# A change to a kernel

A Trainium2 kernel in raw Bass. Each change is traced through the code before it is run; then its result is given, and at the end why.

## The inputs

From the reference program:

~~~python
kernel_name = 'mk_seq_postln_d1_jaxref_r8_f053d9'
~~~

The reference program's inputs, by name, type and shape:

~~~text
L0_attn_q: float32 [4, 512, 128]
L0_attn_Wq: float32 [128, 128]
L0_attn_Wk: float32 [128, 128]
L0_attn_Wv: float32 [128, 128]
L0_attn_Wo: float32 [128, 128]
L0_attn_bo: float32 [128]
L0_ffn_Wqkv: float32 [6, 128, 3072]
L0_ffn_q_scale: float32 [6, 64]
L0_ffn_k_scale: float32 [6, 64]
L0_ffn_Wo: float32 [6, 1024, 128]
L0_ffn_ln_g: float32 [6, 128]
L0_ffn_ln_b: float32 [6, 128]
L0_ffn_W1: float32 [6, 128, 682]
L0_ffn_b1: float32 [6, 682]
L0_ffn_W2: float32 [6, 341, 128]
L0_ffn_b2: float32 [6, 128]
~~~

## The kernel

This version passes the check below. Parts that the changes do not touch are left out, as marked.

~~~python
from contextlib import ExitStack
import numpy as np
import concourse.bass as bass
from concourse import mybir
F32 = mybir.dt.float32
BF16 = mybir.dt.bfloat16
F16 = mybir.dt.float16
U16 = mybir.dt.uint16
ALU = mybir.AluOpType
ACT = mybir.ActivationFunctionType
AX = mybir.AxisListType
P = 128
B, L, C = 4, 512, 128
TPB = L // P
# ... lines 15 to 23 left out
HEADS, DH = 16, 64
INNER = HEADS * DH
PAIRS = HEADS // 2
WIN = 32
WPT = P // WIN
FF = int(C * 4 * 2 / 3)
FCH = -(-FF // P)
BIAS = 2 * FF + FCH * P
FFN_COLS = BIAS + 2 * FCH + 3
STAGED = 3
GH = 4
GROUPS = HEADS // GH
UNITS = DEPTH * B
QUARTERS = UNITS * GROUPS
LAG_FF = 7
STEPS_ALL = QUARTERS + 9
def alibi_attention(nc, args, state, first_weights):
    x, eye, wqkvT, woT, bo, q_const, k_const, relu_const, slope_const = args
    x_shift, x1_tok, ident, identb, halfneg, eps = state
    with ExitStack() as ctx:
# ... lines 44 to 66 left out
        prob = sb("a_prob", [P, 2, 4, L])
# ... lines 68 to 83 left out
        turnq_mm, turnk_mm, qT_ok, kT_ok, p1_mm, max_ok, m_ok, m_mm, mT_ok, mrow_ok = map(
            sem, ["a_turnq_mm", "a_turnk_mm", "a_qT_ok", "a_kT_ok", "a_p1_mm", "a_max_ok", "a_m_ok", "a_m_mm",
                  "a_mT_ok", "a_mrow_ok"])
        sT_mm, exp_ok, o_mm, oT_ok, back_mm, rden_ok, o_ok, oc_mm, oc_ok, y_mm = map(
# ... lines 88 to 97 left out
        def run(batch, eng, tail):
# ... lines 99 to 102 left out
            if tail is not None:
# ... lines 104 to 108 left out
        def _(sp):
# ... lines 110 to 113 left out
            sp.dma_start(bo_sb[:], bo.broadcast_to([P, C])).then_inc(loaded, 16)
# ... lines 115 to 118 left out
            for to, weights, arrived in first_weights:
                sp.dma_start(to, weights).then_inc(arrived, 16)
# ... lines 121 to 129 left out
        def _(pe):
            def first_pass(b, g, units):
                for unit in units:
                    i, h, u = unit // 4, 4 * g + unit % 4, 16 * g + unit
                    upto(pe, max_ok, b, 64, u - 1)
# ... lines 135 to 155 left out
            def scores(b, g, j, half):
                if j == 0 and half == 0:
                    pe.wait_ge(mrow_ok, (b * 4 + g + 1) * 48)
                u = 8 * g + 2 * j + half
                upto(pe, exp_ok, b, 32, u - 1)
                for n in range(2):
                    h = 4 * g + 2 * half + n
                    out = sT_bank[:, 2 * half + n, :]
                    pe.matmul(out, kT[:, h, j * P:(j + 1) * P], qT[:, h, :], start=True, stop=True)
                    for piece in range(SLOPE_PARTS[h]):
                        last = pe.matmul(out[:, j * P:(j + 1) * P], relu_sb[:, 1, :], slope_sb[:, h, piece, :],
                                         start=False, stop=True, skip_group_check=True)
                last.then_inc(sT_mm, 1)
            def weigh(b, g, j):
                upto(pe, exp_ok, b, 32, 8 * g + 2 * j + 2)
                if j == 0:
                    upto(pe, oT_ok, b, 4, g)
                for n in range(4):
                    last = pe.matmul(o_bank[32 * n:32 * n + 32, :], v_ext[:, j, 4 * g + n, :],
                                     prob[:, j % 2, n, :], start=(j == 0), stop=(j == TPB - 1),
# ... lines 176 to 199 left out
            def turn(b, n):
                if n == 0:
                    upto(pe, split_ok, b, 2, 2)
                    upto(pe, max_ok, b, 64, 0)
                for tok, bank, mm, ok in ((q_tok, max_bank[0], turnq_mm, qT_ok), (k_tok, max_bank[1], turnk_mm, kT_ok)):
                    upto(pe, ok, b, 4, n)
                    for k in range(2):
                        p = 2 * n + k
                        for t in range(TPB):
                            last = pe.matmul(bank[:].bitcast(BF16)[:, (4 * k + t) * P:(4 * k + t + 1) * P],
# ... lines 210 to 218 left out
            def project_out(b):
                upto(pe, oc_ok, b, 1, 1)
                for t in range(TPB):
                    last = pe.matmul(misc[:, t, :], ocT[:, t, :], wo_sb[:], start=True, stop=True)
                last.then_inc(y_mm, 1)
# ... lines 224 to 229 left out
            def tail(b):
                turn_back(b, 3)
                turn_outputs(b)
                project_out(b)
                turn_x1(b)
            def batch(b, behind, ahead):
# ... lines 236 to 248 left out
                if behind:
                    project_out(b - 1)
# ... lines 251 to 253 left out
                for half in range(2):
                    scores(b, 0, 0, half)
# ... lines 256 to 258 left out
                for g in range(4):
                    for j in range(3):
                        for half in range(2):
                            if g < 3:
                                first_pass(b, g + 1, range(4 * j + 4 + 2 * half, 4 * j + 6 + 2 * half))
                            scores(b, g, j + 1, half)
# ... lines 265 to 276 left out
                    if g < 3:
                        for half in range(2):
                            scores(b, g + 1, 0, half)
# ... lines 280 to 285 left out
        def _(act):
            def copy(out, in_):
                return act.activation(out, in_, ACT.Copy)
            def turned_x(b):
# ... lines 290 to 292 left out
                copy(xT[:, b % 2], misc[:]).then_inc(xT_ok, 1)
            def projections(b):
                act.wait_ge(qkv_mm, b + 1)
                copy(qkv[:, b * TPB:b * TPB + 2, :], sT_bank[:, 0:2, 0:3 * C]).then_inc(qkv_ok, 1)
            def tail(b):
                upto(act, oc_mm, b, 1, 1)
                upto(act, y_mm, b, 1, 0)
                copy(ocT[:], misc[:]).then_inc(oc_ok, 1)
            def batch(b, behind, ahead):
# ... lines 302 to 304 left out
                copy(v_ext[:, :, :, 0:AD], qkv[:, bass.ds(b * TPB, TPB), 2 * C:3 * C].rearrange(
                    "p t (h d) -> p t h d", d=AD)).then_inc(v_ok, 1)
                upto(act, m_mm, b, 4, 1)
                copy(mT[:], turned_maxima).then_inc(mT_ok, 1)
                for g in range(4):
                    for j in range(TPB):
                        for half in range(2):
# ... lines 312 to 314 left out
                            act.activation(prob[:, j % 2, 2 * half:2 * half + 2, :],
                                           sT_bank[:, 2 * half:2 * half + 2, :], ACT.Exp).then_inc(exp_ok, 1)
                    if g < 3:
                        upto(act, m_mm, b, 4, g + 2)
                        copy(mT[:], turned_maxima).then_inc(mT_ok, 1)
                    upto(act, o_mm, b, 16, 4 * g + 4)
                    upto(act, back_mm, b, 4, g)
                    copy(oT[:], o_bank[:]).then_inc(oT_ok, 1)
# ... lines 323 to 331 left out
        def _(pool):
# ... lines 333 to 340 left out
            def times(out, in_, n):
                ones = factor[:, n:n + 1].unsqueeze(2).unsqueeze(3).broadcast_to([P, TPB, AH, AD])
                return pool.tensor_tensor(out, in_, ones, ALU.mult)
# ... lines 344 to 363 left out
            def tail(b):
                upto(pool, mv_ok, b, 1, 1)
                upto(pool, x1_ok, b, 1, 0)
                pool.tensor_tensor(rstd[:], mv[:, :, 1], eps[:, 0:TPB], ALU.add).then_inc(eps_ok, 1)
# ... lines 368 to 379 left out
        def _(dve):
            def maxima(b, g, units):
                for unit in units:
# ... lines 383 to 386 left out
                    dve.tensor_reduce(negmax[:, unit // 4, unit % 4:unit % 4 + 1], max_bank[u % 2][:], AX.X, ALU.max,
                                      negate=True).then_inc(max_ok, 1)
            def split_maxima(b, g):
                upto(dve, max_ok, b, 64, 16 * g + 16)
# ... lines 391 to 399 left out
            def divide(b, g):
# ... lines 401 to 407 left out
                dve.tensor_tensor(o_tok[:, :, 4 * g:4 * g + 4, :], src[:, :, :, 0:AD],
                                  rden[:].unsqueeze(3).broadcast_to([P, TPB, 4, AD]), ALU.mult).then_inc(o_ok, 1)
# ... lines 410 to 412 left out
            def turned(b, n):
                for turned_to, bank, mm, ok in ((qT, max_bank[0], turnq_mm, qT_ok), (kT, max_bank[1], turnk_mm, kT_ok)):
                    upto(dve, mm, b, 4, n + 1)
                    for a in range(2):
                        src = bank[64 * a:64 * a + 64, :].bitcast(BF16).rearrange("p (k l) -> p k l", k=2)
                        last = dve.tensor_copy(turned_to[0:64, 4 * n + a:4 * n + a + 3:2, :], src)
                    last.then_inc(ok, 1)
            def statistics(b):
                upto(dve, y_mm, b, 1, 1)
                dve.tensor_tensor(total[:], misc[:], rows(b), ALU.add).then_inc(sum_ok, 1)
                upto(dve, sum_ok, b, 1, 1)
                dve.tensor_tensor(total[:], total[:], bo_sb[:].unsqueeze(1).broadcast_to([P, TPB, C]),
                                  ALU.add).then_inc(res_ok, 1)
# ... lines 426 to 435 left out
            def normalize(b):
                upto(dve, rstd_ok, b, 1, 1)
                upto(dve, x1T_mm, b, 1, 0)
                for t in range(TPB):
                    last = dve.tensor_scalar(x1[:, t, :], total[:, t, :], mv[:, t, 0:1], rstd[:, t:t + 1],
                                             ALU.subtract, ALU.mult)
                last.then_inc(x1_ok, 1)
                upto(dve, x1_ok, b, 1, 1)
                dve.tensor_scalar(rows(b), x1[:], 1.0, None, ALU.mult)
# ... lines 445 to 494 left out
def value_half(wv_in, k, wqkv, layer, a):
    to = wv_in[:, k].rearrange("p (q a d) -> p a q d", a=2, d=DH)[:, a]
    at = 2 * INNER + a * (INNER // 2)
    return to, wqkv[layer][:, at:at + INNER // 2].rearrange("p (q d) -> p q d", d=DH)
# ... lines 499 to 553 left out
def projection_block(wqk, wqkv, layer, part, half):
    to = wqk[:, layer % 2, part, half, :].rearrange("p (h d) -> p h d", d=DH // 2)
    columns = wqkv[layer][:, part * INNER:(part + 1) * INNER].rearrange("p (h g d) -> p g h d", g=2, d=DH // 2)
    return to, columns[:, half]
def local_layers(nc, args, state, held):
# ... lines 559 to 561 left out
    with ExitStack() as ctx:
# ... lines 563 to 568 left out
        w1_sb, w2_sb = ffn_sb[:, 0:2 * FF], ffn_sb[:, 2 * FF:2 * FF + FCH * P]
        b_lin, b_gate = (ffn_sb[:, BIAS + FCH * k:BIAS + FCH * (k + 1)] for k in range(2))
# ... lines 571 to 573 left out
        mask_sb = sb("mask_sb", [P, 8, 2 * WIN])
        tiny = sb("tiny", [P, 1])
        same_head = sb("same_head", [P, P])
        pick_head = sb("pick_head", [P, GH])
# ... lines 578 to 581 left out
        rq = sb("rq", [P, 2, TPB * GH])
        rq8 = sb("rq8", [P, 2, TPB * GH])
        pk = sb("pk", [P, 4, L])
        pq = sb("pq", [P, 4, L])
        kfin = sb("kfin", [P, 2, L])
        qfin = sb("qfin", [P, 2, L])
        qpair = sb("qpair", [P, 2, L])
        kpad = sb("kpad", [P, 2, 2, WIN + L])
        s_in = sb("s_in", [P, 2, TPB * GH, 2 * WIN])
        s_max = sb("s_max", [P, TPB * GH])
        lower = sb("lower", [P, 2, TPB * GH])
        prob = sb("prob", [P, 2, TPB * GH, 2 * WIN])
        den = sb("den", [P, TPB * GH])
        rden = sb("rden", [P, TPB * GH])
        pT = sb("pT", [P, 2, 2, TPB * GH, WIN])
        zT = sb("zT", [P, 2, WPT, TPB, GH, WIN])
# ... lines 598 to 604 left out
        hid = sb("hid", [P, FCH, L])
        bank_a = ps("bank_a", [P, 2, L])
        bank_z = ps("bank_z", [P, WPT, L])
        bank_y = ps("bank_y", [P, L])
        bank_f = ps("bank_f", [P, L])
        const_in, const_ok, prev_zero, kpad_zero = map(sem, ["const_in", "const_ok", "prev_zero", "kpad_zero"])
        k_mm, q_mm, sumk_mm, sumq_mm, s_mm, z_mm, y_mm = map(
            sem, ["k_mm", "q_mm", "sumk_mm", "sumq_mm", "s_mm", "z_mm", "y_mm"])
        xk_mm, xt_mm, xnT_mm, gate_mm, lin_mm, ff_mm = map(
            sem, ["xk_mm", "xt_mm", "xnT_mm", "gate_mm", "lin_mm", "ff_mm"])
        sqk_ok, sqq_ok, lnk_ok, rk_ok, lnq_ok, rq_ok, exp_ok, z01_ok, z23_ok, xk_ok, xnT_ok, gelu_ok = map(
            sem, ["sqk_ok", "sqq_ok", "lnk_ok", "rk_ok", "lnq_ok", "rq_ok", "exp_ok", "z01_ok", "z23_ok", "xk_ok",
                  "xnT_ok", "gelu_ok"])
        sqk0_ok, sqq0_ok, pk2_ok, pq2_ok = map(sem, ["sqk0_ok", "sqq0_ok", "pk2_ok", "pq2_ok"])
        pk_ok, pq_ok, floor_ok, den_ok, rden_ok, pT_ok, mask_ok, max_ok, rq8_ok, lower_ok = map(
            sem, ["pk_ok", "pq_ok", "floor_ok", "den_ok", "rden_ok", "pT_ok", "mask_ok", "max_ok", "rq8_ok", "lower_ok"])
        xa_ok, xf_ok, bn_ok, mv_ok, xn_ok, hid_ok = map(sem, ["xa_ok", "xf_ok", "bn_ok", "mv_ok", "xn_ok", "hid_ok"])
        sumk_ok, sumq_ok, rotk_ok, kfin_ok, qfin_ok, pn_ok, eps_ok, rstd_ok = map(
            sem, ["sumk_ok", "sumq_ok", "rotk_ok", "kfin_ok", "qfin_ok", "pn_ok", "eps_ok", "rstd_ok"])
        kpad_in, qpair_in, prev_in = sem("kpad_in"), sem("qpair_in"), sem("prev_in")
        def after(eng, s, n, each=1):
            if n >= 0:
                eng.wait_ge(s, (n + 1) * each)
        def quarter(n):
            return 0 <= n < QUARTERS
        def unit_at(s, stage):
            u, left = divmod(s - LAG_FF - stage, GROUPS)
            return u if left == 0 and 0 <= u < UNITS else None
        def rows_at(s):
            u, left = divmod(s - 1, GROUPS)
            return u if left == 0 and 0 <= u < UNITS else None
        def layer_of(u):
            return u // B
        def cols(u, lo=0, hi=P, shift=0):
            at = (u % B) * XW + shift
            return x_shift[lo:hi, at:at + L]
        def tile_cols(u, t):
            at = (u % B) * XW + t * P
            return x_shift[:, at:at + P]
        block = ctx.enter_context(nc.Block())
        @block.sync
        def _(sp):
            for hh in range(GH):
                for part in range(2):
                    for half in range(2):
                        at = 2 * part * DH + half * (DH // 2)
                        sp.dma_start(scale_sb[32 * hh:32 * hh + 32, 2 * part + half, :],
                                     qk_scales.rearrange("a (l n) -> (a n) l", l=DEPTH)[at:at + DH // 2], allow_slow_non_contiguous=True
                                     ).then_inc(const_in, 16)
            sp.dma_start(rot_sb[:], rot_base).then_inc(const_in, 16)
            sp.dma_start(mask_sb[:], masks).then_inc(const_in, 16)
            def load_projection(layer):
                for part in range(2):
                    for half in range(2):
                        sp.dma_start(*projection_block(wqk_sb, wqkv, layer, part, half)).then_inc(qk_loaded, 16)
            def step(s):
                n = s
                if quarter(n):
                    after(sp, kfin_ok, n)
                    after(sp, s_mm, n - 1)
# ... lines 665 to 680 stand in the diff
                    after(sp, z_mm, 4 * (u - 2) + 3)
                    sp.dma_start(xk_prev[WIN:P, u % 2], xk_own[0:P - WIN, u % 2]).then_inc(prev_in, 16)
                    sp.dma_start(xk_prev[0:WIN, u % 2, 1:TPB], xk_own[P - WIN:P, u % 2, 0:TPB - 1]).then_inc(prev_in, 16)
                layer, left = divmod(s, 16)
                if left == 2 and layer + 1 < DEPTH:
                    after(sp, q_mm, 16 * layer - 1)
                    load_projection(layer + 1)
                layer, left = divmod(s - 4 * B - LAG_FF - 2, 16)
                if left == 0 and 0 <= layer < DEPTH - 1:
                    after(sp, xf_ok, B * layer + B - 1)
                    sp.dma_start(ffn_sb[:], ffn[layer + 1]).then_inc(ffn_loaded, 16)
            sp.wait_ge(prev_zero, 1)
            sp.wait_ge(kpad_zero, 1)
            for s in range(STEPS_ALL):
                step(s)
        @block.tensor
        def _(pe):
            def project(n, part, mm):
                u, g = divmod(n, GROUPS)
                for half in range(2):
                    last = pe.matmul(bank_a[:, half, :],
                                     wqk_sb[:, layer_of(u) % 2, part, half, g * P:(g + 1) * P], cols(u),
                                     start=True, stop=True)
                last.then_inc(mm, 1)
            def weigh_rows(n):
                u = n // GROUPS
                for t in range(TPB):
                    for c, rows in enumerate((xk_prev, xk_own)):
                        for w in range(WPT):
                            at = slice(WIN * w, WIN * w + WIN)
                            last = pe.matmul(bank_z[:, w, t * P:(t + 1) * P], rows[at, u % 2, t, :],
                                             pT[at, n % 2, c, t * GH:(t + 1) * GH, :].rearrange("p h q -> p (h q)"),
                                             start=(c == 0), stop=(c == 1), skip_group_check=True)
                last.then_inc(z_mm, 1)
            def project_out(n):
                u, g = divmod(n, GROUPS)
                for hh in range(GH):
                    last = pe.matmul(bank_y[:].rearrange("p (t w q) -> p t w q", w=WPT, q=WIN),
                                     wvo[:, layer_of(u), GH * g + hh, :],
                                     zT[:, n % 2, :, :, hh, :].rearrange("p w t q -> p t w q"),
                                     start=(g == 0 and hh == 0), stop=(g == GROUPS - 1 and hh == GH - 1),
                                     skip_group_check=True)
                last.then_inc(y_mm, 1)
            def scores(n):
                for t in range(TPB):
                    for p in range(2):
                        for w in range(WPT):
                            at = t * P + w * WIN
                            c = (t % 2) * 2 * P + p * P
                            last = pe.matmul(bank_z[WIN * w:WIN * w + WIN, t // 2, c:c + P],
                                             qpair[:, p, at:at + WIN],
                                             kpad[:, p, :, at:at + 2 * WIN], start=True, stop=True,
                                             skip_group_check=True)
                last.then_inc(s_mm, 1)
            def first_half(out, u, half, j):
                n = min(P, FF - j * P)
                return pe.matmul(out[0:n, :], w1_sb[:, half * FF + j * P:half * FF + j * P + n], xnT[:],
                                 start=True, stop=True)
            def turn(out, tiles, mm):
                for t in range(TPB):
                    last = pe.matmul(out[:, t * P:(t + 1) * P], tiles(t), ident[:], start=True, stop=True,
                                     is_transpose=True)
                last.then_inc(mm, 1)
            def step(s):
                n, c, e, h = s, s - 1, s - 3, s - 4
                u_sum, u_back, u_gate, u_lin, u_out = (unit_at(s, k) for k in (1, 2, 3, 4, 5))
                u_rows = rows_at(s)
                if quarter(n):
                    after(pe, qk_loaded, layer_of(n // GROUPS), 64)
                    after(pe, sqq_ok, n - 1)
                    after(pe, pq_ok, n - 1)
                    after(pe, xf_ok, n // GROUPS - B)
                    project(n, 1, k_mm)
                if quarter(c):
                    after(pe, sumq_ok, c)
                    after(pe, floor_ok, c)
                    v = unit_at(s - 1, 3)
                    if v is not None:
                        after(pe, gelu_ok, v)
                    v = unit_at(s - 1, 4)
                    if v is not None:
                        after(pe, hid_ok, v)
                    for t in range(TPB):
# ... lines 764 to 773 stand in the diff
                    project(n, 0, q_mm)
# ... lines 775 to 796 stand in the diff
                    after(pe, xa_ok, u_sum)
                    turn(bank_z[:, 2, :], lambda t: tile_cols(u_sum, t), xt_mm)
                if u_rows is not None:
                    turn(bank_z[:, 2, :], lambda t: tile_cols(u_rows, t), xk_mm)
                if u_back is not None:
                    after(pe, xn_ok, u_back)
                    turn(bank_z[:, 3, :], lambda t: xn[:, t, :], xnT_mm)
                if u_gate is not None:
                    after(pe, ffn_loaded, layer_of(u_gate), 16)
                    after(pe, xnT_ok, u_gate)
                    after(pe, floor_ok, min(n, QUARTERS - 1))
                    for j in range(FCH):
                        last = first_half((bank_z[:, 2, :], bank_z[:, 3, :], bank_f)[j], u_gate, 1, j)
                    last.then_inc(gate_mm, 1)
                if u_lin is not None:
                    after(pe, gelu_ok, u_lin)
                    after(pe, floor_ok, min(n, QUARTERS - 1))
                    after(pe, lnq_ok, min(c, QUARTERS - 1))
                    for j in range(FCH):
                        last = first_half((bank_z[:, 2, :], bank_z[:, 3, :], bank_f)[j], u_lin, 0, j)
                    last.then_inc(lin_mm, 1)
                if u_out is not None:
                    after(pe, hid_ok, u_out)
                    for j in range(FCH):
                        m = min(P, FF - j * P)
# ... lines 822 to 827 stand in the diff
        @block.scalar
        def _(act):
            def copy(out, in_):
                return act.activation(out, in_, ACT.Copy)
            def exponentials(n, lo, hi):
                for i in range(lo, hi):
                    last = act.activation(prob[:, n % 2, i, :], s_in[:, n % 2, i, :], ACT.Exp,
                                          bias=lower[:, n % 2, i:i + 1], scale=rq8[:, n % 2, i:i + 1])
# ... lines 836 to 852 stand in the diff
                    after(act, den_ok, d - 2)
                    exponentials(d, 0, 5)
                if quarter(n):
# ... lines 856 to 861 stand in the diff
                    act.activation(rq[:, c % 2], bank_f[:, 0:TPB * GH], ACT.Ln, bias=tiny[:]).then_inc(lnq_ok, 1)
                    after(act, lnq_ok, c)
                    act.activation(rq[:, c % 2], rq[:, c % 2], ACT.Exp, scale=-0.5).then_inc(rq_ok, 1)
# ... lines 865 to 872 stand in the diff
                    act.activation(sq[:, 0, :], bank_a[:, 0, :], ACT.Square).then_inc(sqq0_ok, 1)
                    after(act, pq2_ok, n)
                    act.activation(sq[:, 1, :], bank_a[:, 1, :], ACT.Square).then_inc(sqq_ok, 1)
                    after(act, floor_ok, n)
# ... lines 877 to 888 stand in the diff
                    copy(xk_own[:, u_rows % 2].rearrange("p t c -> p (t c)"), bank_z[:, 2, :]).then_inc(xk_ok, 1)
                if u_back is not None:
                    after(act, ffn_loaded, layer_of(u_back), 16)
# ... lines 892 to 897 stand in the diff
                step(s)
        @block.gpsimd
        def _(pool):
            def step(s):
                n, e = s, s - 3
                u_back = unit_at(s, 2)
                if quarter(e):
                    after(pool, rden_ok, e)
                    pool.tensor_tensor(prob[:, e % 2], prob[:, e % 2],
                                       rden[:].unsqueeze(2).broadcast_to([P, TPB * GH, 2 * WIN]),
                                       ALU.mult).then_inc(pn_ok, 1)
                if u_back is not None:
                    after(pool, mv_ok, u_back)
                    after(pool, xn_ok, u_back - 1)
                    pool.tensor_tensor(rstd[:], mv[:, :, 1], eps[:, 0:TPB], ALU.add).then_inc(eps_ok, 1)
                    after(pool, eps_ok, u_back)
                    pool.tensor_tensor(rstd[:], rstd[:], halfneg[:, 0:TPB], ALU.pow).then_inc(rstd_ok, 1)
                if quarter(n):
                    after(pool, sqk_ok, n)
                    after(pool, sumk_mm, n - 1)
                    pool.tensor_tensor(sumk[:], sq[:, 0, :], sq[:, 1, :], ALU.add).then_inc(sumk_ok, 1)
                    after(pool, pk_ok, n)
                    pool.tensor_tensor(pk[:, 0, :], pk[:, 0, :], pk[:, 1, :], ALU.subtract)
                    pool.tensor_tensor(pk[:, 2, :], pk[:, 2, :], pk[:, 3, :], ALU.add).then_inc(rotk_ok, 1)
                    after(pool, sqq_ok, n)
                    after(pool, sumq_mm, n - 1)
                    pool.tensor_tensor(sumq[:], sq[:, 0, :], sq[:, 1, :], ALU.add).then_inc(sumq_ok, 1)
                    after(pool, rk_ok, n)
                    after(pool, rotk_ok, n)
                    after(pool, kpad_in, n - 1, 128)
# ... lines 928 to 934 stand in the diff
            pool.memset(same_head[:], 0.0)
            pool.memset(pick_head[:], 0.0)
            pool.memset(xk_prev[:].rearrange("p a t c -> p (a t c)"), 0.0).then_inc(prev_zero, 1)
            pool.wait_ge(prev_zero, 1)
            for hh in range(GH):
                pool.memset(same_head[32 * hh:32 * hh + 32, 32 * hh:32 * hh + 32], 1.0)
                last = pool.memset(pick_head[32 * hh:32 * hh + 32, hh:hh + 1], 1.0)
            last.then_inc(const_ok, 1)
            for s in range(STEPS_ALL):
                step(s)
        @block.vector
        def _(dve):
            def factors(n, part):
                layer = layer_of(n // GROUPS)
                first, second = (scale_sb[:, 2 * part + half, layer:layer + 1] for half in range(2))
                return first, second, rot_sb[:, 2 * part, :], rot_sb[:, 2 * part + 1, :]
            def second_products(n, part, out):
                first, second, cos, sin = factors(n, part)
                dve.scalar_tensor_tensor(out[:, 1, :], bank_a[:, 1, :], second, sin, ALU.mult, ALU.mult)
                return dve.scalar_tensor_tensor(out[:, 2, :], bank_a[:, 1, :], second, cos, ALU.mult, ALU.mult)
            def first_products(n, part, out):
                first, second, cos, sin = factors(n, part)
                dve.scalar_tensor_tensor(out[:, 0, :], bank_a[:, 0, :], first, cos, ALU.mult, ALU.mult)
                return dve.scalar_tensor_tensor(out[:, 3, :], bank_a[:, 0, :], first, sin, ALU.mult, ALU.mult)
# ... lines 959 to 975 stand in the diff
                    for t in range(TPB):
# ... lines 977 to 990 stand in the diff
                    second_products(n, 0, pq).then_inc(pq2_ok, 1)
                    after(dve, sumk_mm, n)
                    after(dve, kfin_ok, n - 1)
# ... lines 994 to 1007 stand in the diff
                    after(dve, den_ok, d)
                    after(dve, pn_ok, d - 1)
                    dve.reciprocal(rden[:], den[:]).then_inc(rden_ok, 1)
                if u_out is not None:
                    after(dve, ff_mm, u_out)
                    lo, hi = cols(u_out, 0, 64), cols(u_out, 64, P, 1)
# ... lines 1014 to 1024 stand in the diff
                    for t in range(TPB):
                        last = dve.bn_stats(stats[:, t, :], bank_z[:, 2, t * P:(t + 1) * P])
                    last.then_inc(bn_ok, 1)
                    after(dve, bn_ok, u_sum)
                    for t in range(TPB):
                        last = dve.bn_aggr(mv[:, t, :], stats[:, t, :])
                    last.then_inc(mv_ok, 1)
                if u_lin is not None:
                    after(dve, lin_mm, u_lin)
                    for j, bank in enumerate((bank_z[:, 2, :], bank_z[:, 3, :], bank_f)):
                        m = min(P, FF - j * P)
# ... lines 1036 to 1041 stand in the diff
                step(s)
def last_norm(nc, out, x_shift, x1_tok, ident, halfneg, eps):
    out_v = out.rearrange("b (t p) c -> b p t c", p=P)
    with ExitStack() as ctx:
        def sb(name, shape, dt=F32):
            return ctx.enter_context(nc.sbuf_tensor(name, shape, dt))
        def sem(name):
            return ctx.enter_context(nc.semaphore(name))
        feat = sb("feat", [P, TPB, P])
        total = sb("total", [P, TPB, P])
        stats = sb("f_stats", [P, TPB, 6])
        mv = sb("f_mv", [P, TPB, 2])
        rstd = sb("f_rstd", [P, TPB])
        y = sb("f_y", [P, B, TPB, P])
        turned = ctx.enter_context(nc.psum_tensor("f_turned", [P, TPB, P], F32))
        feat_ok, turn_mm, sum_ok, bn_ok, mv_ok, eps_ok, rstd_ok, y_ok, stored = map(
            sem, ["feat_ok", "turn_mm", "sum_ok", "f_bn_ok", "f_mv_ok", "f_eps_ok", "f_rstd_ok", "f_y_ok", "stored"])
        block = ctx.enter_context(nc.Block())
        @block.scalar
        def _(act):
            for b in range(B):
                if b:
                    act.wait_ge(turn_mm, b)
                act.activation(feat[0:64].rearrange("p t n -> p (t n)"), x_shift[0:64, b * XW:b * XW + L], ACT.Copy)
                act.activation(feat[64:P].rearrange("p t n -> p (t n)"), x_shift[64:P, b * XW + 1:b * XW + 1 + L],
                               ACT.Copy).then_inc(feat_ok, 1)
# ... lines 1068 to 1078 left out
        def _(dve):
            for b in range(B):
# ... lines 1081 to 1083 left out
                dve.tensor_tensor(total[:], turned[:], x1_tok[:, b * TPB:(b + 1) * TPB, :], ALU.add).then_inc(sum_ok, 1)
# ... lines 1085 to 1093 left out
                for t in range(TPB):
                    last = dve.tensor_scalar(y[:, b, t, :], total[:, t, :], mv[:, t, 0:1], rstd[:, t:t + 1],
                                             ALU.subtract, ALU.mult)
                last.then_inc(y_ok, 1)
        @block.gpsimd
        def _(pool):
            for b in range(B):
# ... lines 1101 to 1103 left out
                pool.tensor_tensor(rstd[:], mv[:, :, 1], eps[:], ALU.add).then_inc(eps_ok, 1)
# ... lines 1105 to 1114 left out
def rotary_base():
    half = np.arange(0, DH, 2, dtype=np.float32)
# ... lines 1117 to 1120 left out
    power = (t - L // 2) / np.float32(WIN // 2)
# ... lines 1122 to 1125 left out
    return np.ascontiguousarray(np.tile(rows.transpose(2, 0, 1), (GH, 1, 1)))
def window_masks():
    i = np.arange(P)[:, None] % WIN
    j = np.arange(2 * WIN)[None, :]
    ok = (j >= i) & (j <= i + WIN)
    first = ok & ~((np.arange(P)[:, None] < WIN) & (j < WIN))
    low = np.float32(-(2.0 ** 100))
    return np.stack([np.where(m, np.float32(0), low) for m in [first] * GH + [ok] * GH], 1).astype(np.float32)
# ... lines 1134 to 1143 left out
def alibi_rows():
# ... lines 1145 to 1148 left out
    for i in range(TPB):
        here = (tile == i)[None, :]
        sign = np.where(i > tile, -1.0, 1.0)
        back = np.where(tile > i, -1.0, 1.0)
        for part in three_parts(slope * inside):
            q_rows.append(part * here)
            k_rows.append(np.broadcast_to(sign, (AH, L)))
            q_rows.append(np.broadcast_to(-back, (AH, L)))
            k_rows.append(part * here)
        for part in three_parts(np.broadcast_to(slope, (AH, L))):
            q_rows.append(part * here)
            k_rows.append(np.broadcast_to(-float(P) * np.abs(i - tile), (AH, L)))
# ... lines 1161 to 1169 left out
def attention_then_local_layers(nc, A, out):
    with ExitStack() as ctx:
# ... lines 1172 to 1180 left out
        wv_in = staging.enter_context(nc.sbuf_tensor("wv_in", [P, STAGED, INNER], F32, side="right"))
# ... lines 1182 to 1203 left out
def laid_out(i):
# ... lines 1205 to 1214 left out
    pad = FCH * P - FF
    w2 = np.concatenate([i["L0_ffn_W2"], np.zeros((DEPTH, pad, C), np.float32)], 1)
    w2 = w2.reshape(DEPTH, FCH, P, C).transpose(0, 2, 1, 3).reshape(DEPTH, P, FCH * C)
    b1 = np.concatenate([i["L0_ffn_b1"].reshape(DEPTH, 2, FF), np.zeros((DEPTH, 2, pad), np.float32)], -1)
# ... lines 1219 to 1239 left out
~~~

## The check

Each version is built for the chip and then run in the instruction-level simulator with its race detector on. The run must end, and the outputs must be finite and agree with the reference within bounds. A version can fail by a data race, a semaphore race, a deadlock, NaN or inf, wrong values, a read of memory that it has not written, or a refusal by the build. The simulator fills memory that was never written with NaN and refuses most reads of bytes that still belong to an earlier tile. The race detector takes semaphore waits and drains, with what follows from them, as order. Queue order serves between TensorE's matmuls and transposes, except in the row-tile case below; on another engine it does not order a compute instruction's write after an earlier compute instruction's read, whatever the distance. It also counts as data races, when nothing orders them, two engines on one PSUM bank and 32-partition quadrant, reads included; two matmuls from different row tiles of one tiling mode into one bank and quadrant; and two Pool instructions in which different Q7 cores both read or both write the same 16 partitions, the cores being counted from each operand's start partition. A wait on an engine's compute instruction covers its earlier compute instructions. Most reads of SBUF or PSUM bytes last written under another tensor's name are refused, padding included.

## Change 1, to the kernel above

~~~diff
--- before.py
+++ after.py
@@ -665,16 +665,14 @@
                     for hh in range(GH):
                         p, e = hh // 2, hh % 2
                         for half in range(2):
-                            to = 64 * e + 32 * half
+                            to = 64 * half + 32 * e
                             sp.dma_start(kpad[to:to + 32, p, e, WIN:WIN + L],
                                          kfin[32 * hh:32 * hh + 32, half, :]).then_inc(kpad_in, 16)
                     after(sp, qfin_ok, n)
-                    for hh in range(GH):
-                        p, e = hh // 2, hh % 2
+                    for p in range(2):
                         for half in range(2):
-                            to = 64 * e + 32 * half
-                            sp.dma_start(qpair[to:to + 32, p, :],
-                                         qfin[32 * hh:32 * hh + 32, half, :]).then_inc(qpair_in, 16)
+                            sp.dma_start(qpair[64 * half:64 * half + 64, p, :],
+                                         qfin[64 * p:64 * p + 64, half, :]).then_inc(qpair_in, 16)
                 u = rows_at(s)
                 if u is not None:
                     after(sp, xk_ok, u)
@@ -764,10 +762,16 @@
                         last = pe.matmul(bank_f[:, t * GH:(t + 1) * GH], sumq[:, t * P:(t + 1) * P], pick_head[:],
                                          start=True, stop=True, skip_group_check=True)
                     last.then_inc(sumq_mm, 1)
-                    after(pe, kpad_in, c, 128)
-                    after(pe, qpair_in, c, 128)
-                    after(pe, z01_ok, c - 3)
-                    scores(c)
+                for stage, back, ok in ((2, 0, xn_ok), (2, 1, xnT_ok), (3, 1, gelu_ok), (4, 1, hid_ok), (5, 1, xf_ok)):
+                    v = unit_at(s - back, stage)
+                    if v is not None:
+                        after(pe, ok, v)
+                if quarter(e):
+                    after(pe, pT_ok, e)
+                    after(pe, mask_ok, c - 1)
+                    after(pe, xk_ok, e // GROUPS)
+                    after(pe, prev_in, e // GROUPS, 32)
+                    weigh_rows(e)
                 if quarter(n):
                     after(pe, sqk_ok, n)
                     after(pe, pk_ok, n)
@@ -775,22 +779,6 @@
                     after(pe, sumk_ok, n)
                     after(pe, lnq_ok, n - 1)
                     pe.matmul(bank_f[:], same_head[:], sumk[:], start=True, stop=True).then_inc(sumk_mm, 1)
-                for stage, back, ok in ((2, 0, xn_ok), (2, 1, xnT_ok), (3, 1, gelu_ok), (4, 1, hid_ok), (5, 1, xf_ok)):
-                    v = unit_at(s - back, stage)
-                    if v is not None:
-                        after(pe, ok, v)
-                if quarter(e):
-                    after(pe, pT_ok, e)
-                    after(pe, mask_ok, min(c, QUARTERS - 1))
-                    after(pe, xk_ok, e // GROUPS)
-                    after(pe, prev_in, e // GROUPS, 32)
-                    weigh_rows(e)
-                if quarter(h):
-                    after(pe, z01_ok, h)
-                    after(pe, z23_ok, h)
-                    if h % GROUPS == 0:
-                        after(pe, xa_ok, h // GROUPS - 1)
-                    project_out(h)
                 if quarter(e):
                     after(pe, z23_ok, e)
                 if u_sum is not None:
@@ -822,6 +810,17 @@
                         last = pe.matmul(bank_z[:, 3, :], w2_sb[0:m, j * P:(j + 1) * P], hid[0:m, j, :],
                                          start=(j == 0), stop=(j == FCH - 1))
                     last.then_inc(ff_mm, 1)
+                if quarter(h):
+                    after(pe, z01_ok, h)
+                    after(pe, z23_ok, h)
+                    if h % GROUPS == 0:
+                        after(pe, xa_ok, h // GROUPS - 1)
+                    project_out(h)
+                if quarter(c):
+                    after(pe, kpad_in, c, 128)
+                    after(pe, qpair_in, c, 64)
+                    after(pe, z01_ok, min(c - 2, QUARTERS - 1))
+                    scores(c)
             pe.wait_ge(const_ok, 1)
             for s in range(STEPS_ALL):
                 step(s)
@@ -836,17 +835,8 @@
                 return last
             def step(s):
                 n, c, d, e = s, s - 1, s - 2, s - 3
-                u_back, u_gelu = unit_at(s, 2), unit_at(s, 4)
+                u_back, u_gate = unit_at(s, 2), unit_at(s, 3)
                 u_rows = rows_at(s)
-                if u_gelu is not None:
-                    act.preload_act_table(ACT.Gelu)
-                    after(act, gate_mm, u_gelu)
-                    after(act, ff_mm, u_gelu - 1)
-                    for j, bank in ((2, bank_f), (0, bank_z[:, 2, :]), (1, bank_z[:, 3, :])):
-                        m = min(P, FF - j * P)
-                        last = act.activation(hid[0:m, j, :], bank[0:m, :], ACT.Gelu, bias=b_gate[0:m, j:j + 1])
-                    last.then_inc(gelu_ok, 1)
-                    act.preload_act_table_set("natural_log_exp_and_others")
                 if quarter(d):
                     after(act, lower_ok, d)
                     after(act, pT_ok, d - 2)
@@ -856,6 +846,8 @@
                     after(act, k_mm, n)
                     after(act, sumq_ok, n - 1)
                     act.activation(sq[:, 0, :], bank_a[:, 0, :], ACT.Square).then_inc(sqk0_ok, 1)
+                if quarter(d):
+                    exponentials(d, 5, 8)
                 if quarter(c):
                     after(act, sumq_mm, c)
                     after(act, rq8_ok, c - 2)
@@ -865,8 +857,14 @@
                 if quarter(n):
                     after(act, pk2_ok, n)
                     act.activation(sq[:, 1, :], bank_a[:, 1, :], ACT.Square).then_inc(sqk_ok, 1)
+                if quarter(e):
+                    after(act, z_mm, e)
+                    after(act, y_mm, e - 2)
+                    z = zT[:, e % 2].rearrange("p w t h q -> p w (t h q)")
+                    copy(z[:, 0:2, :], bank_z[:, 0:2, :]).then_inc(z01_ok, 1)
+                    copy(z[:, 2:4, :], bank_z[:, 2:4, :]).then_inc(z23_ok, 1)
                 if quarter(d):
-                    exponentials(d, 5, TPB * GH).then_inc(exp_ok, 1)
+                    exponentials(d, 8, 11)
                 if quarter(n):
                     after(act, q_mm, n)
                     after(act, sumk_ok, n)
@@ -877,12 +875,8 @@
                     act.activation(rk[:], rk[:], ACT.Ln).then_inc(lnk_ok, 1)
                     after(act, lnk_ok, n)
                     act.activation(rk[:], rk[:], ACT.Exp, scale=-0.5).then_inc(rk_ok, 1)
-                if quarter(e):
-                    after(act, z_mm, e)
-                    after(act, y_mm, e - 2)
-                    z = zT[:, e % 2].rearrange("p w t h q -> p w (t h q)")
-                    copy(z[:, 0:2, :], bank_z[:, 0:2, :]).then_inc(z01_ok, 1)
-                    copy(z[:, 2:4, :], bank_z[:, 2:4, :]).then_inc(z23_ok, 1)
+                if quarter(d):
+                    exponentials(d, 11, TPB * GH).then_inc(exp_ok, 1)
                 if u_rows is not None:
                     after(act, xk_mm, u_rows)
                     after(act, z_mm, 4 * (u_rows - 2) + 3)
@@ -892,6 +886,15 @@
                     after(act, xnT_mm, u_back)
                     after(act, lin_mm, u_back - 1)
                     act.activation(xnT[:], bank_z[:, 3, :], ACT.Identity, bias=ln_b, scale=ln_g).then_inc(xnT_ok, 1)
+                if u_gate is not None:
+                    act.preload_act_table(ACT.Gelu)
+                    after(act, gate_mm, u_gate)
+                    after(act, ff_mm, u_gate - 1)
+                    for j, bank in ((2, bank_f), (0, bank_z[:, 2, :]), (1, bank_z[:, 3, :])):
+                        m = min(P, FF - j * P)
+                        last = act.activation(hid[0:m, j, :], bank[0:m, :], ACT.Gelu, bias=b_gate[0:m, j:j + 1])
+                    last.then_inc(gelu_ok, 1)
+                    act.preload_act_table_set("natural_log_exp_and_others")
             act.preload_act_table_set("natural_log_exp_and_others")
             act.wait_ge(const_ok, 1)
             for s in range(STEPS_ALL):
@@ -928,7 +931,7 @@
                     pool.tensor_tensor(kfin[:, 0, :], rk[:], pk[:, 0, :], ALU.mult)
                     pool.tensor_tensor(kfin[:, 1, :], rk[:], pk[:, 2, :], ALU.mult).then_inc(kfin_ok, 1)
                     after(pool, pq_ok, n)
-                    after(pool, qpair_in, n - 1, 128)
+                    after(pool, qpair_in, n - 1, 64)
                     pool.tensor_tensor(qfin[:, 0, :], pq[:, 0, :], pq[:, 1, :], ALU.subtract)
                     pool.tensor_tensor(qfin[:, 1, :], pq[:, 2, :], pq[:, 3, :], ALU.add).then_inc(qfin_ok, 1)
             pool.memset(tiny[:], 1e-37)
@@ -959,17 +962,6 @@
             def step(s):
                 n, c, d, e = s, s - 1, s - 2, s - 3
                 u_add, u_sum, u_back, u_lin, u_out = (unit_at(s, k) for k in (0, 1, 2, 4, 5))
-                if quarter(n):
-                    after(dve, k_mm, n)
-                    after(dve, kfin_ok, n - 1)
-                    second_products(n, 1, pk).then_inc(pk2_ok, 1)
-                    after(dve, sqk0_ok, n)
-                    first_products(n, 1, pk).then_inc(pk_ok, 1)
-                if quarter(e):
-                    after(dve, pn_ok, e)
-                    after(dve, z_mm, e - 2)
-                    dve.transpose(pT[:, e % 2].rearrange("p k h q -> p h k q"),
-                                  prob[:, e % 2].rearrange("p h (k n) -> p h k n", n=WIN)).then_inc(pT_ok, 1)
                 if u_back is not None:
                     after(dve, rstd_ok, u_back)
                     after(dve, xnT_mm, u_back - 1)
@@ -977,14 +969,17 @@
                         last = dve.tensor_scalar(xn[:, t, :], bank_z[:, 2, t * P:(t + 1) * P], mv[:, t, 0:1],
                                                  rstd[:, t:t + 1], ALU.subtract, ALU.mult)
                     last.then_inc(xn_ok, 1)
-                if quarter(c):
-                    after(dve, s_mm, c)
-                    after(dve, exp_ok, c - 2)
-                    dve.tensor_tensor(s_in[:, c % 2, 0:8, :], bank_z[:, 0, :].rearrange("p (h n) -> p h n", n=2 * WIN),
-                                      mask_sb[:], ALU.add)
-                    dve.tensor_tensor(s_in[:, c % 2, 8:16, :],
-                                      bank_z[:, 1, :].rearrange("p (h n) -> p h n", n=2 * WIN),
-                                      mask_sb[:, 4:5, :].broadcast_to([P, 8, 2 * WIN]), ALU.add).then_inc(mask_ok, 1)
+                if quarter(e):
+                    after(dve, pn_ok, e)
+                    after(dve, z_mm, e - 2)
+                    dve.transpose(pT[:, e % 2].rearrange("p k h q -> p h k q"),
+                                  prob[:, e % 2].rearrange("p h (k n) -> p h k n", n=WIN)).then_inc(pT_ok, 1)
+                if quarter(n):
+                    after(dve, k_mm, n)
+                    after(dve, kfin_ok, n - 1)
+                    second_products(n, 1, pk).then_inc(pk2_ok, 1)
+                    after(dve, sqk0_ok, n)
+                    first_products(n, 1, pk).then_inc(pk_ok, 1)
                 if quarter(n):
                     after(dve, q_mm, n)
                     after(dve, qfin_ok, n - 1)
@@ -994,14 +989,6 @@
                     dve.tensor_scalar(rk[:], bank_f[:], 1e-24, None, ALU.max).then_inc(floor_ok, 1)
                     after(dve, sqq0_ok, n)
                     first_products(n, 0, pq).then_inc(pq_ok, 1)
-                if quarter(c):
-                    after(dve, mask_ok, c)
-                    dve.tensor_reduce(s_max[:], s_in[:, c % 2], AX.X, ALU.max, negate=True).then_inc(max_ok, 1)
-                    after(dve, rq_ok, c)
-                    dve.tensor_scalar(rq8[:, c % 2], rq[:, c % 2], 1e12, 8.0, ALU.min, ALU.mult).then_inc(rq8_ok, 1)
-                    after(dve, max_ok, c)
-                    after(dve, rq8_ok, c)
-                    dve.tensor_tensor(lower[:, c % 2], s_max[:], rq8[:, c % 2], ALU.mult).then_inc(lower_ok, 1)
                 if quarter(d):
                     after(dve, exp_ok, d)
                     dve.tensor_reduce(den[:], prob[:, d % 2], AX.X, ALU.add).then_inc(den_ok, 1)
@@ -1014,11 +1001,6 @@
                     dve.scalar_tensor_tensor(lo, bank_z[0:64, 3, :], b2_sb[0:64], lo, ALU.add, ALU.add)
                     dve.scalar_tensor_tensor(hi, bank_z[64:P, 3, :], b2_sb[64:P], hi, ALU.add,
                                              ALU.add).then_inc(xf_ok, 1)
-                if u_add is not None:
-                    after(dve, y_mm, 4 * u_add + 3)
-                    lo, hi = cols(u_add, 0, 64), cols(u_add, 64, P, 1)
-                    dve.tensor_tensor(lo, bank_y[0:64, :], lo, ALU.add)
-                    dve.tensor_tensor(hi, bank_y[64:P, :], hi, ALU.add).then_inc(xa_ok, 1)
                 if u_sum is not None:
                     after(dve, xt_mm, u_sum)
                     after(dve, xn_ok, u_sum - 1)
@@ -1036,6 +1018,27 @@
                         last = dve.scalar_tensor_tensor(hid[0:m, j, :], bank[0:m, :], b_lin[0:m, j:j + 1],
                                                         hid[0:m, j, :], ALU.add, ALU.mult)
                     last.then_inc(hid_ok, 1)
+                if quarter(c):
+                    after(dve, s_mm, c)
+                    after(dve, exp_ok, c - 2)
+                    dve.tensor_tensor(s_in[:, c % 2, 0:8, :], bank_z[:, 0, :].rearrange("p (h n) -> p h n", n=2 * WIN),
+                                      mask_sb[:], ALU.add)
+                    dve.tensor_tensor(s_in[:, c % 2, 8:16, :],
+                                      bank_z[:, 1, :].rearrange("p (h n) -> p h n", n=2 * WIN),
+                                      mask_sb[:, 4:5, :].broadcast_to([P, 8, 2 * WIN]), ALU.add).then_inc(mask_ok, 1)
+                if quarter(c):
+                    after(dve, mask_ok, c)
+                    dve.tensor_reduce(s_max[:], s_in[:, c % 2], AX.X, ALU.max, negate=True).then_inc(max_ok, 1)
+                    after(dve, rq_ok, c)
+                    dve.tensor_scalar(rq8[:, c % 2], rq[:, c % 2], 1e12, 8.0, ALU.min, ALU.mult).then_inc(rq8_ok, 1)
+                    after(dve, max_ok, c)
+                    after(dve, rq8_ok, c)
+                    dve.tensor_tensor(lower[:, c % 2], s_max[:], rq8[:, c % 2], ALU.mult).then_inc(lower_ok, 1)
+                if u_add is not None:
+                    after(dve, y_mm, 4 * u_add + 3)
+                    lo, hi = cols(u_add, 0, 64), cols(u_add, 64, P, 1)
+                    dve.tensor_tensor(lo, bank_y[0:64, :], lo, ALU.add)
+                    dve.tensor_tensor(hi, bank_y[64:P, :], hi, ALU.add).then_inc(xa_ok, 1)
             dve.memset(kpad[:].rearrange("p a b n -> p (a b n)"), 0.0).then_inc(kpad_zero, 1)
             dve.wait_ge(const_in, 16 * 18)
             for s in range(STEPS_ALL):
~~~

### Trace

1. The diff, hunk by hunk.
- SP: `kpad` destination rows become `64 * half + 32 * e`; `qpair` is filled by 4 DMAs of 64 rows instead of 8 of 32.
- PE: `scores(c)` (banks `bank_z` 0 and 1, `s_mm`) moves to the end of the step. The stage waits and `weigh_rows(e)` (all four `bank_z` banks) move before the `sqk_ok`/`pk_ok` waits and `project(n, 0, q_mm)`. The mask wait becomes `mask_ok, c - 1`. `project_out(h)` moves later. The `z01_ok` wait becomes `min(c - 2, QUARTERS - 1)`, and `qpair_in` uses 64.
- ACT: Gelu moves from stage 4, step start, to stage 3, step end. Exponentials are split 0-5, 5-8, 8-11, 11-16. The `zT` copies move earlier.
- Pool: the `qpair_in` unit becomes 64.
- DVE: order becomes u_back, transpose, k products, q products, den/rden, u_out, u_sum, u_lin, mask/max/lower, u_add.

2. Does the new row layout still pair q with k? `qfin[64 * p:64 * p + 64, half]` holds heads 2p and 2p+1 on 32 rows each, so head 2p+e lands in `qpair` rows 64·half+32·e. `kpad[to:to + 32, p, e]` with `to = 64 * half + 32 * e` names the same rows. The other rows of block e stay zero from `dve.memset(kpad...)`. Columns of block e therefore contract only head 2p+e. The values agree.

3. Are the DMA counts right? `kpad_in` gets 4·2·16 = 128 per quarter and `qpair_in` gets 2·2·16 = 64. PE waits `qpair_in, c, 64` and Pool waits `qpair_in, n - 1, 64`. Overwriting `kpad` and `qpair` sits behind `after(sp, s_mm, n - 1)`. Closed.

4. Does the late `scores` make a cycle in a middle step, s=20? PE ends the step with `scores(19)`, needing `kpad_in` 19. SP issues that in its step 19 after `kfin_ok` 19 and `s_mm` 18, the latter from the end of PE step 19. DVE takes mask 19 near the end of step 20. ACT uses `lower_ok` 18, from DVE step 19. ACT's `z_mm` 17 needs `pT_ok` 17, which DVE now does second in its step, after `pn_ok` 17, which rests on `rden_ok` 17 from DVE step 19. No cycle there.

5. Are banks 0 and 1 safe for `scores(c)`? Step s copies out `weigh_rows(s-3)`, and `z01_ok` at c-2 = s-3 covers that copy. At s=2 there is no weigh: `scores(1)` follows PE's wait on `pk_ok` 2, a DVE increment later than mask 0 in DVE step 1. In steady state weigh waits on `mask_ok` c-1, so earlier mask reads are finished. Closed.

6. Are banks 2 and 3 free when the earlier `weigh_rows(e)` writes them? Readers are `xn`, `xnT`, Gelu, hid and xf, all named in the stage wait tuple, plus the ACT copy `copy(xk_own[:, u_rows % 2]..., bank_z[:, 2, :]).then_inc(xk_ok, 1)`. For the last, `rows_at(s)` gives u at s = 4u+1. The next weigh is at s = 4u+2 with e = 4u-1, and it waits only `xk_ok, e // GROUPS`, which is u-1. So what covers copy u?
- For s-1 ≥ 9, `(2, 1, xnT_ok)` names `unit_at(s - 1, 2)`, an ACT increment after the xk copy in the same ACT step. Covered.
- At u=1: the turn is at s=5 and weigh(3) at s=6. `unit_at(5, 2)` is divmod(5-7-2, 4) = (-1, 0), so None. That wait is absent.

7. Can another chain order ACT's copy 1 (end of ACT step 5) before PE's `weigh_rows(3)` at s=6? The PE waits up to that point:
- `sqq_ok` 5: ACT step 5, before the copy.
- `pq_ok` 5, `floor_ok` 5: DVE step 5, resting on ACT squares before the copy.
- `sumq_ok` 5: Pool, on `sqq_ok` 5.
- `pT_ok` 3: DVE step 6, transpose before any `sqk0_ok` 6 wait; it needs `pn_ok` 3, then `rden_ok` 3, then `den_ok` 3, then `exp_ok` 3. `exp_ok` 3 comes from `exponentials(d, 11, TPB * GH)`, the ACT work immediately before the xk copy.
- `mask_ok` 4: DVE step 5, on `s_mm` 4 and `exp_ok` 2; `kpad_in` 4 and `qpair_in` 4 come from SP step 4, before SP's wait on `xk_ok` 1. DVE's earlier `rq_ok` work is also ahead of the copy.
- `xk_ok` 0 and `prev_in` for unit 0: unit 0 only.
The first ACT increment after the copy is `sqk0_ok` 6, and nothing waits for it before weigh(3). Previously `after(pe, sqk_ok, n)` with n=6 stood ahead of weigh and covered the copy. It now stands behind. PE writes `bank_z[:, 2]` while ACT's read of that bank is unordered. The Trainium skill's PSUM page says different engines must be guarded by bank × quadrant. Finding: a write after read across engines with no order. In time, the den, Pool multiply and transpose chain probably runs longer than the copy, but that is not order.

8. Is the unclamped mask wait reachable at the tail? `quarter(e)` holds to e = QUARTERS-1, at s = QUARTERS+2, and `STEPS_ALL` is QUARTERS+9. There c-1 = QUARTERS, so `after(pe, mask_ok, c - 1)` wants QUARTERS+1. DVE increments `mask_ok` once per `quarter(c)`, so QUARTERS in all. PE would stop there for ever. The removed form was `min(c, QUARTERS - 1)`. This is a second, certain fault, met far later than s=6.

9. Gelu at stage 3: ACT waits `gate_mm` for u_gate in the same step. PE issues the gate after `floor_ok` n and `xnT_ok` of the previous step. The next step's `sumq` matmul into `bank_f` waits `gelu_ok` through `unit_at(s - 1, 3)`. `hid` reuse waits `ff_mm` u-1. Closed.

10. `project_out(h)` after the FFN blocks reads `zT` for h, copied in the previous step. ACT's rewrite waits `y_mm` e-2, incremented in PE step s-1. DVE's late u_add reads `bank_y` after `y_mm`, and PE's first write of the next unit waits `xa_ok`. Closed.

11. Two faults stand: the unordered PE write against ACT's read of `bank_z` bank 2 at step 6, and the starved `mask_ok` wait at step QUARTERS+2. The race is met first, in unit 1 of the first layer; no semaphore chain in the printed code closes it. The forecast is a data race on that PSUM bank. If the detector did not flag it, the run would hang.

Verdict before the run: it fails with a data race (chance of passing: 2 in 100).

### Result

The version failed with a data race.

~~~text
PsumBankConflict: PSUM bank conflict (core 0): PE WRITE(bank_z) and the earlier Activation READ(bank_z) both use PSUM bank 4, partitions 0-31, and nothing orders them: the earlier instruction is Activation instruction #306 and engine PE is only synchronized with Activation instructions through #305.
Prior Instruction I-16201 : ACT Activation wait:S[xk_mm]>=2 out=[dt.float32@xk_own_set+512:[[1024, 128], [1, 512]]] in=[dt.float32@bank_z_set+1024:[[2048, 128], [1, 512]], 0, 1, 0] func=ActivationFunctionType.Copy  update:S[xk_ok]++1
Current Instruction I-6229 :  PE Matmult out=[dt.float32@bank_z_set+1024:[[2048, 128], [1, 128]]] in=[dt.float32@pT_set+132096:[[2048, 32], [1, 128]], dt.float32@xk_prev_set+65536:[[1024, 32], [1, 128]]] start_tensor_calc=True stop_tensor_calc=False tile_size=(32, 128) tile_position=(64, 0) 
~~~

## Trying a fix

Steps 6 and 7 found this: the Activation read is the `xk_own` copy waiting `xk_mm` >= 2, so unit 1; the PE write is `weigh_rows(3)` on `bank_z[:, 2]`, PSUM bank 4. PE must wait for that `xk_ok`; step 8's unclamped `mask_ok` wait is mended too.

~~~diff
--- before.py
+++ after.py
@@ -769,6 +769,6 @@
                 if quarter(e):
                     after(pe, pT_ok, e)
-                    after(pe, mask_ok, c - 1)
-                    after(pe, xk_ok, e // GROUPS)
+                    after(pe, mask_ok, min(c - 1, QUARTERS - 1))
+                    after(pe, xk_ok, min((e + 1) // GROUPS, UNITS - 1))
                     after(pe, prev_in, e // GROUPS, 32)
                     weigh_rows(e)
~~~

At s=6, `(e + 1) // GROUPS` is 1, so PE waits for the copy made in ACT step 5, whose own needs lie in PE step 5 or earlier; no cycle follows. Both clamps keep the last weigh, at s = QUARTERS+2, within the counts of `xk_ok` and `mask_ok`. The remaining risk is another unordered pair among the many moved blocks that the first message hid. Chance of passing: 85 in 100.

The patched version passed the check.

The pass confirms that the weigh at step 6 is now ordered after unit 1's copy, and that every wait at the drain steps is met; the patched version was not run on a chip. It cures the fault, and the clamp mends the starved wait that step 8 found. No run tested either line alone. At step 6 all four banks of `weigh_rows(3)` now wait for a copy that reads one of them.

## Why change 1 failed

The rule that decides is in the Trainium skill's PSUM page: a write by one engine and a read by another on one bank and quadrant need an order. In the starting kernel `after(pe, sqk_ok, n)` stood ahead of `weigh_rows` and covered the copy. On a chip an overlap would raise `PSUM_COLLISION` and spoil data; whether the DVE and Pool chain always outlasts the copy was not run, so harm is unclear.

The trace in hindsight. The forecast was right, and steps 6 and 7 decided it; the message confirms them. Step 8's `mask_ok` fault is real in the code: at s = QUARTERS+2 the wait wants QUARTERS+1 of only QUARTERS increments. The hang itself was not run; the patched version clamps that wait and lacks the fault. It also keeps the new row layout, the Gelu move and the late `scores`, so its pass supports the closings in steps 2, 3, 4, 5, 9 and 10. Step 6's list of readers of banks 2 and 3 leaves out DVE's `bn_stats` and ACT's `zT` copies; the waits on `xn_ok` and, in the step before, `z23_ok` cover them. Step 7's remark on timing was a guess, and the finding did not rest on it.

To carry over. When a block that accesses a PSUM bank moves ahead of a semaphore wait, list which accesses by other engines, reads or writes, to that bank and quadrant the wait covered, and test the early steps where conditional pipeline waits are still absent. Test a removed `min(...)` clamp at the drain steps too.
